# A change to a kernel

A Trainium2 kernel in raw Bass. Each change is traced through the code before it is run; then its result is given, and at the end why.

## The inputs

From the reference program:

~~~python
kernel_name = 'mk_adj_preln_d2_adj_r2_c40eba'
_drawn_inputs = setup_inputs
def setup_inputs(seed: int=0):
    np.random.seed(seed)
    _w = jnp.asarray
    def _rec_inputs():
        import jax
        import jax.numpy as jnp
        _gk = jax.random.key(seed)
        x = -0.0002037 + 1 * jax.random.normal(jax.random.fold_in(_gk, 1), (5000, 128), jnp.float32)
        _a = jax.random.bernoulli(jax.random.fold_in(_gk, 2), 0.0032, (5000, 5000))
        _af = _a.astype(jnp.float32)
        adj = _af
        return (x, adj)
    x, adj = _rec_inputs()
    def _L0_gnn_setup():
        import jax, jax.numpy as jnp
        import numpy as np
        N = 5000
        F = 128
        C = 16
        AL = 0.1
        EPS = 1e-12
        key = jax.random.key(seed)
        k1, k2, k3, k4 = jax.random.split(key, 4)
        A = (jax.random.uniform(k1, (N, N)) > 0.99).astype(jnp.float32)
        x = jax.random.normal(k2, (N, F), dtype=jnp.float32)
        h0 = jax.random.normal(k3, (N, F), dtype=jnp.float32)
        labels = jax.random.randint(k4, (N,), 0, C)
        y = jax.nn.one_hot(labels, C, dtype=jnp.float32)
        return {'input': x, 'A': A, 'h0': h0, 'y': y}
    _L0_gnn_all = _L0_gnn_setup()
    _L0_gnn_in = {k: v for k, v in _L0_gnn_all.items() if k in ('h0', 'y')}
    del _L0_gnn_all
    def _L1_gnn_setup():
        import jax, jax.numpy as jnp
        import numpy as np
        N = 4096
        D = 128
        ALPHA = 0.2
        NEG_INF = -9000000000000000.0
        key = jax.random.key(seed)
        k1, k2, k3, k4, k5, k6 = jax.random.split(key, 6)
        inputs = jax.random.normal(k1, (N, D), dtype=jnp.float32)
        adj = (jax.random.uniform(k2, (N, N)) < 32.0 / N).astype(jnp.float32)
        adj = jnp.maximum(adj, jnp.eye(N, dtype=jnp.float32))
        cmt_weight = jax.random.uniform(k3, (N, 1), dtype=jnp.float32)
        W = jax.random.normal(k4, (D, D), dtype=jnp.float32) * (1.0 / np.sqrt(D))
        a1 = jax.random.normal(k5, (D, 1), dtype=jnp.float32) * 0.1
        a2 = jax.random.normal(k6, (D, 1), dtype=jnp.float32) * 0.1
        return {'inputs': inputs, 'adj': adj, 'cmt_weight': cmt_weight, 'W': W, 'a1': a1, 'a2': a2}
    _L1_gnn_all = _L1_gnn_setup()
    _L1_gnn_in = {k: v for k, v in _L1_gnn_all.items() if k in ('cmt_weight', 'W', 'a1', 'a2')}
    del _L1_gnn_all
    return {'x': x, 'adj': adj, 'L0_gnn_h0': _L0_gnn_in['h0'], 'L0_gnn_y': _L0_gnn_in['y'], 'L1_gnn_cmt_weight': _L1_gnn_in['cmt_weight'], 'L1_gnn_W': _L1_gnn_in['W'], 'L1_gnn_a1': _L1_gnn_in['a1'], 'L1_gnn_a2': _L1_gnn_in['a2']}
def setup_inputs(seed=0):
    import zlib
    import numpy as np
    out = dict(_drawn_inputs(seed))
    spreads = {}
    factors = {'L1_gnn_a1': 3.676}
    for name, (base, spread) in spreads.items():
        noise = np.random.default_rng([zlib.crc32(name.encode()), seed]).standard_normal(out[name].shape)
        drawn = base * np.exp(spread * noise) if base else spread * noise
        out[name] = jnp.asarray(drawn.astype(out[name].dtype))
    for name, factor in factors.items():
        out[name] = (out[name] * factor).astype(out[name].dtype)
    return out
~~~

## The kernel

This version passes the check below. Parts that the changes do not touch are left out, as marked.

~~~python
from contextlib import ExitStack
import concourse.bass as bass
from concourse import mybir
ALU = mybir.AluOpType
ACT = mybir.ActivationFunctionType
F32 = mybir.dt.float32
F16 = mybir.dt.float16
BF16 = mybir.dt.bfloat16
U8 = mybir.dt.uint8
AX = mybir.AxisListType
RMAX = bass.bass_isa.ReduceOp.max
P = 128
N = 5000
F = 128
C = 16
GROUPS = 10
GR = N // GROUPS
T = 4
ST = (GR - P) // (T - 1)
DUP = P - ST
NT = GROUPS * T
GW = T * P
HALF = GROUPS // 2
EVAC_S = 3
SLOTS = 5
EPS = 1e-5
L1_EPS = 1e-12
H_SCALE = 1024.0
B_SCALE = 16384.0
SLOPE = 0.2
MIX = 0.9
PAIRS = NT // 2
F1 = F + 1
TW = 2 * F1 + 1
HT_STEPS, WH_STEPS = (26, 28), (30, 32)
def graph_layers(nc, x, adj, h0, y, w, a1, a2, out, spill, f1_dram):
    with ExitStack() as ctx:
        def sb(name, shape, dt=F32):
            return ctx.enter_context(nc.sbuf_tensor(name, shape, dt))
        def sem(name):
            return ctx.enter_context(nc.semaphore(name))
        mask = sb("mask", [P, HALF, NT, GW], U8)
        xs = sb("xs", [P, NT, F])
# ... lines 44 to 52 left out
        const = sb("const", [P, 8])
        rec = sb("rec", [P, T])
        den = sb("den", [P, 2, T])
        arena = sb("arena", [P, 20620])
        def at(lo, n, dt=F32):
            v = arena[:, lo:lo + n]
            return v if dt == F32 else v.bitcast(dt)
        hm = at(0, NT * TW, F16).rearrange("p (k c) -> p k c", k=NT)
        wh = at(0, NT * TW).rearrange("p (k c) -> p k c", k=NT)[:, :, F1:TW]
# ... lines 62 to 65 left out
        za = at(18944, 1024).rearrange("p (s t c) -> p s t c", s=2, t=T)
        zb = za[:, 0]
        hT = at(19968, 512)
        h0buf = hT.rearrange("p (t c) -> p t c", t=T)
        ystage = at(12920, NT * C).rearrange("p (k c) -> p k c", k=NT)
        wraw = at(13640, F)
        wT = at(13840, F)
# ... lines 73 to 78 left out
        raw_b = at(17016, T * 4 * F1).rearrange("p (t m h c) -> p t m h c", t=T, m=2, h=2)
        nf2, bcol, dcol, bwc, dwc, sc, ac, cc = (at(19576 + NT * i, NT) for i in range(8))
        mw, hsb, f1t = (at(19900 + P * i, P) for i in range(3))
        pm, gm, sm, hs1 = at(20290, 2), at(20294, 2), at(20298, 8), at(20308, 1)
        f12 = at(20480, 2 * NT)
        f1c, f2c = f12[:, 0:NT], f12[:, NT:2 * NT]
        hsum, top = at(20560, 3 * GROUPS), at(20590, 2 * GROUPS)
        sums_a = stage[:, 0:T * (F + F1)].rearrange("p (t c) -> p t c", t=T)
        sums_b = raw_b[:, :, :, 0, :]
        zs = stage[:, :].rearrange("p (t m c) -> p t m c", t=T, m=2)
        ps = ctx.enter_context(nc.psum_tensor("ps", [P, 8, 512], F32))
        bT = [ps[:, b, :].bitcast(BF16)[:, 0:GW] for b in (0, 1)]
# ... lines 91 to 93 left out
        acc_b = ps[:, :, 0:2 * F1].rearrange("p (t m) c -> p t m c", m=2)
# ... lines 95 to 97 left out
        dve_step, pool_step = sem("dve_step"), sem("pool_step")
# ... lines 99 to 101 left out
        za_set, za_split, h_set = sem("za_set"), sem("za_split"), sem("h_set")
        h0_in, h0_added = sem("h0_in"), sem("h0_added")
        adj_in = [sem(f"adj_in{i}") for i in range(SLOTS)]
        blk_t, blk_y = sem("blk_t"), sem("blk_y")
        mask_set, g_set = sem("mask_set"), sem("g_set")
        group_done, staged_a, summed_a = sem("group_done"), sem("staged_a"), sem("summed_a")
        x1_set, spilled = sem("x1_set"), sem("spilled")
# ... lines 109 to 112 left out
        hsb_set, mean_raw, mw_set = sem("hsb_set"), sem("mean_raw"), sem("mw_set")
        pm_set, gm_set, sm_set, bd_set = sem("pm_set"), sem("gm_set"), sem("sm_set"), sem("bd_set")
        row_set, ac_set, bw_set = sem("row_set"), sem("ac_set"), sem("bw_set")
        zx_set, zx_hi, xm_set = sem("zx_set"), sem("zx_hi"), sem("xm_set")
        reloaded, v_set = sem("reloaded"), sem("v_set")
        mp_set, mn_set, m_used = sem("mp_set"), sem("mn_set"), sem("m_used")
        tile_done, evac_s, evac_v = sem("tile_done"), sem("evac_s"), sem("evac_v")
        num_b, rec_b, stage_free = sem("num_b"), sem("rec_b"), sem("stage_free")
        prep, top_set = sem("prep"), sem("top_set")
        out_ready, out_done, relu_turn = sem("out_ready"), sem("out_done"), sem("relu_turn")
        dve_turn, f12_set = sem("dve_turn"), sem("f12_set")
        def rows(src, row0, width, col0=0, ncols=None):
            v = src[bass.ds(row0, GR), :] if not isinstance(row0, int) else src[row0:row0 + GR, :]
            return bass.AP(tensor=v.tensor, offset=v.offset + col0,
                           ap=[[width, P], [ST * width, T], [1, ncols or width]])
        def of_turn(q):
            return (q + HALF) % GROUPS
        def dsn(i, n):
            return slice(i, i + n) if isinstance(i, int) else bass.ds(i, n)
        def one(v, i):
            return v[:, dsn(i, 1)].rearrange("p k c -> p (k c)")
        block = ctx.enter_context(nc.Block())
        @block.sync
        def _(sp):
            def load_f1(q):
                flat = f1_dram[of_turn(q) * T:(of_turn(q) + 1) * T, :]
                sp.dma_start(f1b[:, q % HALF * GW:(q % HALF + 1) * GW],
                             bass.AP(tensor=flat.tensor, offset=flat.offset, ap=[[0, P], [1, GW]])
                             ).then_inc(f1_in, 16)
            for g in range(GROUPS):
                sp.dma_start(xs[:, g * T:(g + 1) * T, :], rows(x, g * GR, F)).then_inc(x_in[g], 16)
            for g in range(GROUPS):
                if g:
                    sp.wait_ge(h0_added, g)
                sp.dma_start(h0buf, rows(h0, g * GR, F)).then_inc(h0_in, 16)
            for s in range(HALF):
                sp.wait_ge(mask_set, (s + 1) * NT)
                sp.dma_start(spill[s], mask[:, s].rearrange("p k c -> p (k c)")).then_inc(spilled, 16)
                sp.wait_ge(spilled, (s + 1) * 16)
            sp.wait_ge(f1t_set, 1)
            sp.dma_start(f1_dram, f1t[0:NT, :]).then_inc(f1_out, 16)
            sp.wait_ge(f1_out, 16)
            load_f1(0)
            for q in range(1, HALF):
                sp.wait_ge(f1_in, q * 16)
                load_f1(q)
            for q in range(GROUPS):
                if q < HALF:
                    sp.wait_ge(v_set, (q + 1) * PAIRS)
                    sp.dma_start(mask[:, q].rearrange("p k c -> p (k c)"), spill[q]).then_inc(reloaded, 16)
                    sp.wait_ge(f1_in, (q + HALF) * 16)
                    load_f1(q + HALF)
                    sp.wait_ge(reloaded, (q + 1) * 16)
                if q == HALF - 1:
                    done = range(HALF)
                elif q >= HALF:
                    done = (q,)
                else:
                    done = ()
                for d in done:
                    sp.wait_ge(out_ready, d + 1)
                    g = (d + HALF) % GROUPS
                    o = out[g * GR:(g + 1) * GR, :]
                    sp.dma_start(bass.AP(tensor=o.tensor, offset=o.offset,
                                         ap=[[F, ST], [ST * F, T], [1, F]]),
                                 xs[0:ST, g * T:(g + 1) * T, :]).then_inc(out_done, 16)
                    sp.dma_start(out[g * GR + T * ST:(g + 1) * GR, :], xs[ST:P, g * T + T - 1, :]
                                 ).then_inc(out_done, 16)
            sp.wait_ge(out_done, 16 * 2 * GROUPS)
        @block.gpsimd
        def _(pool):
# ... lines 184 to 188 left out
            for i, done in ((ident, ident_set), (identb, identb_set)):
                nc.gpsimd.affine_select(out=i[:], in_=i[:], compare_op=ALU.not_equal, fill=1.0,
                                        base=0, pattern=[[-1, P]], channel_multiplier=1).then_inc(done, 1)
            pool.wait_ge(yt_raw, GROUPS)
            pool.wait_ge(wx_set, 2)
            def load(g, i):
                pool.dma_start(abuf[:, i % SLOTS], rows(adj, g * GR, N, i * GR, GR)
                               ).then_inc(adj_in[i % SLOTS], 16)
            def add_parts(p):
                pool.wait_ge(staged_a, p * 2 + 2)
                nc.gpsimd.tensor_tensor(sums_a[:, :, 0:F], sums_a[:, :, 0:F], sums_a[:, :, F1:F + F1],
                                        ALU.add).then_inc(summed_a, 1)
            for i in range(SLOTS):
                load(0, i)
            with pool.Fori(0, GROUPS - 1) as g:
                for i in range(GROUPS):
                    pool.wait_ge(blk_t, g * NT + (i + 1) * T)
                    load(g if i + SLOTS < GROUPS else g + 1, (i + SLOTS) % GROUPS)
                add_parts(g)
            for i in range(SLOTS):
                pool.wait_ge(blk_t, (GROUPS - 1) * NT + (i + 1) * T)
                load(GROUPS - 1, i + SLOTS)
            add_parts(GROUPS - 1)
            pool.wait_ge(pm_set, 2)
            nc.gpsimd.partition_all_reduce(gm, pm, P, RMAX).then_inc(gm_set, 1)
            pool.wait_ge(bw_set, 1)
            for c in range(GROUPS):
                if c:
                    pool.wait_ge(xm_set, c)
                for m, colv in enumerate((bwc, dwc)):
                    nc.gpsimd.tensor_tensor(
                        zs[:, :, m, :], wh[:, c * T:(c + 1) * T, 0:F1],
                        colv[:, c * T:(c + 1) * T].unsqueeze(2).to_broadcast([P, T, F1]),
                        ALU.mult).then_inc(zx_set, 1)
            pool.sem_inc(stage_free, 1)
            pool.wait_ge(ac_set, 2)
            pool.wait_ge(mw_set, 1)
            with pool.Fori(0, GROUPS) as q:
                pool.wait_ge(evac_s, q * EVAC_S + EVAC_S)
                pool.wait_ge(evac_v, q + 1)
                g4 = of_turn(q) * T
                nc.gpsimd.tensor_tensor(sums_b, sums_b, raw_b[:, :, :, 1, :], ALU.add
                                        ).then_inc(pool_step, 1)
                pool.wait_ge(pool_step, q * 7 + 3)
                for m, colv in enumerate((ac, cc)):
                    nc.gpsimd.tensor_tensor(
                        sums_b[:, :, m, :], sums_b[:, :, m, :],
                        colv[:, bass.ds(g4, T)].unsqueeze(2).to_broadcast([P, T, F1]),
                        ALU.mult).then_inc(pool_step, 1)
                pool.wait_ge(pool_step, q * 7 + 5)
                nc.gpsimd.tensor_tensor(sums_b[:, :, 0, :], sums_b[:, :, 0, :], sums_b[:, :, 1, :],
                                        ALU.add).then_inc(num_b, 1)
                pool.wait_ge(rec_b, q + 1)
                nc.gpsimd.tensor_tensor(sums_b[:, :, 1, 0:F], mw.unsqueeze(1).to_broadcast([P, T, F]),
                                        den[:, 0, :].unsqueeze(2).to_broadcast([P, T, F]), ALU.mult
                                        ).then_inc(pool_step, 1)
                pool.wait_ge(pool_step, q * 7 + 6)
                nc.gpsimd.tensor_tensor(sums_b[:, :, 0, 0:F], sums_b[:, :, 0, 0:F],
                                        sums_b[:, :, 1, 0:F], ALU.add).then_inc(pool_step, 1)
                pool.wait_ge(pool_step, q * 7 + 7)
                nc.gpsimd.tensor_tensor(sums_b[:, :, 0, 0:F], sums_b[:, :, 0, 0:F],
                                        rec[:].unsqueeze(2).to_broadcast([P, T, F]), ALU.mult
                                        ).then_inc(pool_step, 1)
                pool.wait_ge(pool_step, q * 7 + 8)
                pool.sem_inc(relu_turn, 1)
                nc.gpsimd.tensor_scalar(sums_b[:, :, 0, 0:F], sums_b[:, :, 0, 0:F], 0.0, None, ALU.max
                                        ).then_inc(pool_step, 1)
                pool.wait_ge(pool_step, q * 7 + 9)
                xg = xs[:, bass.ds(g4, T), :]
                nc.gpsimd.tensor_tensor(xg, xg, sums_b[:, :, 0, 0:F], ALU.add).then_inc(out_ready, 1)
                pool.wait_ge(out_ready, q + 1)
                pool.sem_inc(stage_free, 1)
        @block.tensor
        def _(pe):
            pe.wait_ge(ident_set, 1)
# ... lines 264 to 312 left out
            def group_a(g, first=False, final=False):
                for k in range(NT):
                    ahead = (g if k + 2 < NT else g + 1, (k + 2) % NT)
                    going = not (final and k + 2 >= NT)
                    if not first:
                        if k - 1 in HT_STEPS:
                            pe.wait_ge(ht_set, g * 2 + (HT_STEPS.index(k - 1) - 1))
                        if k - 1 in WH_STEPS:
                            pe.wait_ge(wh_out, g * 2 + (WH_STEPS.index(k - 1) - 1))
                    if going:
                        fill(*ahead)
                    if not first and k in (*HT_STEPS, *WH_STEPS):
                        pe.wait_ge(mask_set, g * NT + (k + 2))
                        if k in HT_STEPS:
                            transpose_h(g - 1, HT_STEPS.index(k))
                        else:
                            project(g - 1, WH_STEPS.index(k))
                    if k == 0 and not first:
                        pe.wait_ge(g_set, g * NT + (k + 1))
                        labels(*ahead)
                    add(g, k, first)
                    if going and (k or first):
                        labels(*ahead)
# ... lines 336 to 356 left out
            def turn(q, first=False):
                for p in range(PAIRS):
                    if first and p % 2 == 0:
                        pe.wait_ge(xm_set, p // 2 + 1)
                    pe.wait_ge(mp_set, q * PAIRS + (p + 1))
                    pe.wait_ge(mn_set, q * PAIRS + (p + 1))
                    for t in range(T):
                        if p == 0 and not first:
                            if t < EVAC_S:
                                pe.wait_ge(evac_s, q * EVAC_S + (t + 1 - EVAC_S))
                            else:
                                pe.wait_ge(evac_v, q)
                        for j in range(2):
                            k = 2 * p + j
                            for m, src in enumerate((mpos, mneg)):
                                last = nc.tensor.matmul(
                                    acc_b[:, t, m, :], src[:, p % 2, j, t * P:(t + 1) * P],
                                    xm[:, k, m].rearrange("p h c -> p (h c)"),
                                    start=(k == 0), stop=(k == NT - 1))
                        if p == PAIRS - 1:
                            last.then_inc(tile_done, 1)
                    if p < PAIRS - 1:
                        last.then_inc(m_used, 1)
                    else:
                        pe.wait_ge(tile_done, q * T + T)
                        pe.sem_inc(m_used, 1)
# ... lines 383 to 386 left out
        def _(act):
# ... lines 388 to 414 left out
            def deviation(p):
                act.wait_ge(var1_set, p + 1)
                nc.scalar.activation(inv[:, dsn(p * T, T)], mv[:, dsn(p * T, T), 1], ACT.Sqrt,
                                     bias=const[:, 0:1]).then_inc(std1_set, 1)
# ... lines 419 to 427 left out
            def group_a(g, first=False, over=False):
                for k in range(NT):
                    if k == 0 and over:
                        act.wait_ge(spilled, g * 16 - 16 * (HALF - 1))
                    act.wait_ge(blk_t, g * NT + (k + 1))
                    nc.scalar.activation(mask[:, dsn(g % HALF, 1), k, :].rearrange("p s c -> p (s c)"),
                                         bT[k % 2], ACT.Copy, scale=2.0).then_inc(mask_set, 1)
                    if first and k % T == 1 and k // T + 1 < GROUPS:
                        split_h(k // T + 1)
                    if not first:
                        if k == 1:
                            stage_a(g - 1)
                        if k == 17:
                            deviation(g - 1)
                        if k - 2 in HT_STEPS:
                            relu_h(g - 1, HT_STEPS.index(k - 2))
                        if k - 2 in WH_STEPS:
                            collect(g - 1, WH_STEPS.index(k - 2))
# ... lines 446 to 450 left out
                group_a(g, over=True)
            stage_a(GROUPS - 1)
            deviation(GROUPS - 1)
            act.wait_ge(ht_raw, 2 * GROUPS)
            for part in range(2):
                relu_h(GROUPS - 1, part)
            for part in range(2):
                collect(GROUPS - 1, part, bY[part])
            act.wait_ge(f1t_raw, 1)
            nc.scalar.copy(f1t[0:NT, :], ps[0:NT, 0, 0:P]).then_inc(f1t_set, 1)
            act.wait_ge(sm_set, 2)
            nc.scalar.activation(bcol, f2c, ACT.Exp, bias=sm[:, 0:1]).then_inc(bd_set, 1)
            nc.scalar.activation(dcol, f2c, ACT.Exp, bias=sm[:, 1:2], scale=SLOPE).then_inc(bd_set, 1)
            def hi_features(c):
                act.wait_ge(zx_set, 2 * c + 2)
                nc.scalar.copy(xm[:, c * T:(c + 1) * T, :, 0, :], zs).then_inc(zx_hi, 1)
            def positive(q, p, first):
                act.wait_ge(v_set, q * PAIRS + (p + 1))
                if p >= 2 or not first:
                    act.wait_ge(m_used, q * PAIRS + (p - 1))
                nc.scalar.activation(mpos[:, p % 2], vbuf[:, p % 4], ACT.Relu, bias=const[:, 1:2]
                                     ).then_inc(mp_set, 1)
            def evacuate(q):
                act.wait_ge(stage_free, q + 1)
                for t in range(EVAC_S):
                    act.wait_ge(tile_done, q * T + (t + 1))
                    nc.scalar.copy(raw_b[:, t].rearrange("p m h c -> p m (h c)"), acc_b[:, t]
                                   ).then_inc(evac_s, 1)
            def turn(q, first=False):
                for p in range(PAIRS):
                    positive(q, p, first)
                    if p == 0 and not first:
                        evacuate(q - 1)
                    if first and p % 2 == 0 and p // 2 + 1 < GROUPS:
                        hi_features(p // 2 + 1)
                    if first and p == 1:
                        act.wait_ge(row_set, 2)
                        nc.scalar.activation(ac, ac, ACT.Exp).then_inc(ac_set, 1)
                        nc.scalar.activation(cc, cc, ACT.Exp).then_inc(ac_set, 1)
            hi_features(0)
            turn(0, first=True)
            with act.Fori(1, GROUPS) as q:
                turn(q)
            evacuate(GROUPS - 1)
        @block.vector
        def _(dve):
            step = [0]
            def chain(ins):
                step[0] += 1
                ins.then_inc(dve_step, 1)
                dve.wait_ge(dve_step, step[0])
            chain(nc.vector.memset(hm[:, :, F:F1], 1.0))
            nc.vector.memset(hm[0:DUP].rearrange("p (g t) c -> p g t c", t=T)[:, :, 1:T, F], 0.0)
# ... lines 504 to 521 left out
            chain(nc.vector.memset(inv[0:DUP].rearrange("p (g t) -> p g t", t=T)[:, :, 1:T], 0.0))
            def normalise(dst, g, tiles=range(T)):
                for t in tiles:
                    k = g * T + t
                    last = nc.vector.tensor_scalar(dst[:, t, :], one(xs, k), mv[:, dsn(k, 1), 0],
                                                   inv[:, dsn(k, 1)], ALU.subtract, ALU.mult)
                return last
            def low_h(c):
                dve.wait_ge(za_split, 2 * c + 2)
                hg = hm[:, c * T:(c + 1) * T]
                nc.vector.tensor_tensor(hg[:, :, F1:F + F1], za[:, c % 2], hg[:, :, 0:F], ALU.subtract
                                        ).then_inc(h_set, 1)
                if c + 1 < GROUPS:
                    if c:
                        dve.wait_ge(h_set, c)
                    normalise(za[:, (c + 1) % 2], c + 1).then_inc(za_set, 1)
            def add_h0(c):
                dve.wait_ge(h0_in, 16 * (c + 1))
                dve.wait_ge(za_set, c + 1)
                xg = xs[:, c * T:(c + 1) * T, :]
                nc.vector.scalar_tensor_tensor(
                    xg.rearrange("p t c -> p (t c)"), hT, 1.0 - MIX, xg.rearrange("p t c -> p (t c)"),
                    ALU.mult, ALU.add).then_inc(h0_added, 1)
            def recip(p):
                dve.wait_ge(staged_a, p * 2 + 2)
                nc.vector.tensor_scalar(rec[:], sums_a[:, :, F], L1_EPS, H_SCALE / MIX, ALU.max, ALU.mult
                                        ).then_inc(prep, 1)
            def recip2(p):
                dve.wait_ge(prep, p * PREP + 1)
                nc.vector.reciprocal(rec[:], rec[:]).then_inc(prep, 1)
            def update(p, t):
                if t == 0:
                    dve.wait_ge(prep, p * PREP + 2)
                    dve.wait_ge(summed_a, p + 1)
                xk = one(xs, p * T + t)
                nc.vector.scalar_tensor_tensor(xk, sums_a[:, t, 0:F], rec[:, t:t + 1], xk,
                                               ALU.mult, ALU.add).then_inc(x1_set, 1)
            def moments(p, t):
                dve.wait_ge(x1_set, p * T + (t + 1))
                dve.sem_inc(dve_turn, 1)
                nc.vector.bn_stats(stats1[:, t, :], one(xs, p * T + t)).then_inc(prep, 1)
            def gather(p):
                dve.wait_ge(prep, p * PREP + 6)
# ... lines 565 to 580 left out
            NEWTON = (
# ... lines 582 to 587 left out
            PREP = 12
# ... lines 589 to 594 left out
            def sum_h(p, part):
# ... lines 596 to 599 left out
                if part:
                    last = nc.vector.tensor_reduce(hsum[:, dsn(p * 3 + 2, 1)], hv[:, 0, 0:DUP], AX.X,
                                                   ALU.add)
                last.then_inc(hs_set, 1)
            def largest(p, part):
                dve.wait_ge(wh_out, p * 2 + (part + 1))
                nc.vector.tensor_reduce(top[:, dsn(p * 2 + part, 1)], wh[:, dsn(p * T + 2 * part, 2), 0:F],
                                        AX.XY, ALU.max, apply_absolute_value=True).then_inc(top_set, 1)
            PARTS = {
                3: lambda p: recip(p), 4: lambda p: recip2(p),
                5: lambda p: update(p, 0), 6: lambda p: update(p, 1),
                7: lambda p: update(p, 2), 8: lambda p: update(p, 3),
                9: lambda p: moments(p, 0), 10: lambda p: moments(p, 1),
# ... lines 613 to 619 left out
            }
            def group_a(g, first=False):
                for k in range(NT):
                    if first and k % T == 0 and k:
                        low_h(k // T)
                    dve.wait_ge(mask_set, g * NT + (k + 1))
                    dve.wait_ge(blk_y, g * NT + (k + 1))
                    m = mask[:, dsn(g % HALF, 1), k, :].rearrange("p s c -> p (s c)")
                    nc.vector.scalar_tensor_tensor(gbuf[:, k % 4, :], m, 0.5, bY[k % 2],
                                                   ALU.mult, ALU.mult).then_inc(g_set, 1)
                    if first and k % T == 2:
                        add_h0(k // T)
                    if not first and k in PARTS:
                        PARTS[k](g - 1)
            normalise(za[:, 0], 0).then_inc(za_set, 1)
            low_h(0)
            group_a(0, first=True)
            with dve.Fori(1, GROUPS) as g:
                group_a(g)
# ... lines 639 to 641 left out
            nc.vector.tensor_copy(f12.rearrange("p (c k) -> p c k", c=2),
                                  wh[:, :, F:F + 2].rearrange("p k c -> p c k")).then_inc(f12_set, 1)
            dve.wait_ge(hs_set, 2 * GROUPS)
            dve.wait_ge(top_set, 2 * GROUPS)
# ... lines 646 to 664 left out
            nc.vector.tensor_scalar(bwc, bcol, sm[:, 3:4], B_SCALE, ALU.mult, ALU.mult)
            nc.vector.tensor_scalar(dwc, dcol, sm[:, 3:4], B_SCALE, ALU.mult, ALU.mult).then_inc(bw_set, 1)
            dve.wait_ge(mean_raw, 1)
            nc.vector.tensor_scalar(mw, ps[:, 2, 0:F], sm[:, 3:4], None, ALU.mult).then_inc(mw_set, 1)
            def low_features(c):
                dve.wait_ge(zx_hi, c + 1)
                xg = xm[:, c * T:(c + 1) * T]
                nc.vector.tensor_tensor(xg[:, :, :, 1, :], zs, xg[:, :, :, 0, :], ALU.subtract
                                        ).then_inc(xm_set, 1)
            DEN = step[0]
            def reciprocals_b(q):
                dve.wait_ge(num_b, q + 1)
                d = sums_b[:, :, 0, F]
                nc.vector.tensor_scalar(den[:, 0, :], d, 0.0, None, ALU.is_equal).then_inc(dve_step, 1)
                dve.wait_ge(dve_step, q * 3 + (DEN + 1))
                nc.vector.tensor_tensor(den[:, 1, :], d, den[:, 0, :], ALU.add).then_inc(dve_step, 1)
                dve.wait_ge(dve_step, q * 3 + (DEN + 2))
                nc.vector.reciprocal(den[:, 1, :], den[:, 1, :]).then_inc(dve_step, 1)
                dve.wait_ge(dve_step, q * 3 + (DEN + 3))
                nc.vector.tensor_scalar(rec[:], den[:, 1, :], sm[:, 2:3], None, ALU.mult).then_inc(rec_b, 1)
            def evacuate(q):
                dve.wait_ge(stage_free, q + 1)
                dve.wait_ge(tile_done, q * T + T)
                nc.vector.tensor_copy(raw_b[:, T - 1].rearrange("p m h c -> p m (h c)"), acc_b[:, T - 1]
                                      ).then_inc(evac_v, 1)
            def compare(q, p, first):
                if p >= 4 or not first:
                    dve.wait_ge(mp_set, q * PAIRS + (p - 3))
                    dve.wait_ge(mn_set, q * PAIRS + (p - 3))
                for j in range(2):
                    k = 2 * p + j
                    m = mask[:, dsn(q % HALF, 1), k, :].rearrange("p s c -> p (s c)")
                    last = nc.vector.scalar_tensor_tensor(
                        vbuf[:, p % 4, j, :], f1b[:, dsn(q % HALF * GW, GW)], nf2[:, k:k + 1], m,
                        ALU.is_gt, ALU.add)
                last.then_inc(v_set, 1)
            def negative(q, p, first):
                dve.wait_ge(v_set, q * PAIRS + (p + 1))
                if p >= 2 or not first:
                    dve.wait_ge(m_used, q * PAIRS + (p - 1))
                nc.vector.tensor_scalar(mneg[:, p % 2], vbuf[:, p % 4], 2.0, None, ALU.is_equal
                                        ).then_inc(mn_set, 1)
            def turn(q, first=False, back=False):
                for p in range(PAIRS + 1):
                    if p == 0 and back:
                        dve.wait_ge(reloaded, q * 16 - 16 * (HALF - 1))
                    if p == 0 and not first:
                        dve.wait_ge(f1_in, q * 16 + 16)
                    if first and p % 2 == 0 and p < PAIRS:
                        low_features(p // 2)
                    if first and p == 0:
                        dve.wait_ge(f1_in, 16)
                    if p < PAIRS:
                        compare(q, p, first)
                    if p == 2 and not first:
                        evacuate(q - 1)
                    if p == 6 and not first:
                        reciprocals_b(q - 1)
                    if p > 0:
                        negative(q, p - 1, first)
            turn(0, first=True)
            with dve.Fori(1, HALF) as q:
                turn(q)
            with dve.Fori(HALF, GROUPS) as q:
                turn(q, back=True)
            evacuate(GROUPS - 1)
            reciprocals_b(GROUPS - 1)
_INS = ["x", "adj", "L0_gnn_h0", "L0_gnn_y", "L1_gnn_W", "L1_gnn_a1", "L1_gnn_a2"]
def kernel(**inputs):
    import numpy as _np
# ... lines 735 to 738 left out
    for name in _INS:
        a = _np.ascontiguousarray(inputs[name])
        arrays[f"in_{name}_dram"] = a
        args.append(nc.dram_tensor(f"in_{name}_dram", a.shape, mybir.dt.from_np(a.dtype),
                                   kind="ExternalInput").ap())
    out = nc.dram_tensor("out_0_dram", (N, F), F32, kind="ExternalOutput").ap()
    spill = nc.dram_tensor("mask_spill", (HALF, P, NT * GW), U8, kind="Internal").ap()
    f1_dram = nc.dram_tensor("f1_row", (NT, P), F32, kind="Internal").ap()
# ... lines 747 to 750 left out
~~~

## The check

Each version is built for the chip and then run in the instruction-level simulator with its race detector on. The run must end, and the outputs must be finite and agree with the reference within bounds. A version can fail by a data race, a semaphore race, a deadlock, NaN or inf, wrong values, a read of memory that it has not written, or a refusal by the build. The simulator fills memory that was never written with NaN and refuses most reads of bytes that still belong to an earlier tile.

## Change 1, to the kernel above

~~~diff
--- before.py
+++ after.py
@@ -21,7 +21,6 @@
 NT = GROUPS * T
 GW = T * P
 HALF = GROUPS // 2
-EVAC_S = 3
 SLOTS = 5
 EPS = 1e-5
 L1_EPS = 1e-12
@@ -66,7 +65,7 @@
         za = at(18944, 1024).rearrange("p (s t c) -> p s t c", s=2, t=T)
         zb = za[:, 0]
         hT = at(19968, 512)
-        h0buf = hT.rearrange("p (t c) -> p t c", t=T)
+        h0buf = za[:, 1]
         ystage = at(12920, NT * C).rearrange("p (k c) -> p k c", k=NT)
         wraw = at(13640, F)
         wT = at(13840, F)
@@ -84,7 +83,7 @@
         f1c, f2c = f12[:, 0:NT], f12[:, NT:2 * NT]
         hsum, top = at(20560, 3 * GROUPS), at(20590, 2 * GROUPS)
         sums_a = stage[:, 0:T * (F + F1)].rearrange("p (t c) -> p t c", t=T)
-        sums_b = raw_b[:, :, :, 0, :]
+        num = raw_b[:, :, 0, 0, :]
         zs = stage[:, :].rearrange("p (t m c) -> p t m c", t=T, m=2)
         ps = ctx.enter_context(nc.psum_tensor("ps", [P, 8, 512], F32))
         bT = [ps[:, b, :].bitcast(BF16)[:, 0:GW] for b in (0, 1)]
@@ -116,10 +115,11 @@
         zx_set, zx_hi, xm_set = sem("zx_set"), sem("zx_hi"), sem("xm_set")
         reloaded, v_set = sem("reloaded"), sem("v_set")
         mp_set, mn_set, m_used = sem("mp_set"), sem("mn_set"), sem("m_used")
-        tile_done, evac_s, evac_v = sem("tile_done"), sem("evac_s"), sem("evac_v")
-        num_b, rec_b, stage_free = sem("num_b"), sem("rec_b"), sem("stage_free")
+        tile_done, evac, fin = sem("tile_done"), sem("evac"), sem("fin")
+        none_set, mean_in, rec_b = sem("none_set"), sem("mean_in"), sem("rec_b")
+        relu_set, stage_free = sem("relu_set"), sem("stage_free")
         prep, top_set = sem("prep"), sem("top_set")
-        out_ready, out_done, relu_turn = sem("out_ready"), sem("out_done"), sem("relu_turn")
+        out_ready, out_done = sem("out_ready"), sem("out_done")
         dve_turn, f12_set = sem("dve_turn"), sem("f12_set")
         def rows(src, row0, width, col0=0, ncols=None):
             v = src[bass.ds(row0, GR), :] if not isinstance(row0, int) else src[row0:row0 + GR, :]
@@ -144,11 +144,14 @@
             for g in range(GROUPS):
                 if g:
                     sp.wait_ge(h0_added, g)
+                else:
+                    sp.wait_ge(h_set, GROUPS)
                 sp.dma_start(h0buf, rows(h0, g * GR, F)).then_inc(h0_in, 16)
-            for s in range(HALF):
-                sp.wait_ge(mask_set, (s + 1) * NT)
-                sp.dma_start(spill[s], mask[:, s].rearrange("p k c -> p (k c)")).then_inc(spilled, 16)
-                sp.wait_ge(spilled, (s + 1) * 16)
+                if g < HALF:
+                    sp.wait_ge(mask_set, (g + 1) * NT)
+                    sp.dma_start(spill[g], mask[:, g].rearrange("p k c -> p (k c)")
+                                 ).then_inc(spilled, 16)
+                    sp.wait_ge(spilled, (g + 1) * 16)
             sp.wait_ge(f1t_set, 1)
             sp.dma_start(f1_dram, f1t[0:NT, :]).then_inc(f1_out, 16)
             sp.wait_ge(f1_out, 16)
@@ -198,9 +201,21 @@
                 pool.wait_ge(staged_a, p * 2 + 2)
                 nc.gpsimd.tensor_tensor(sums_a[:, :, 0:F], sums_a[:, :, 0:F], sums_a[:, :, F1:F + F1],
                                         ALU.add).then_inc(summed_a, 1)
+            def low_h(c):
+                pool.wait_ge(za_split, 2 * c + 2)
+                hg = hm[:, c * T:(c + 1) * T]
+                nc.gpsimd.tensor_tensor(hg[:, :, F1:F + F1], za[:, c % 2], hg[:, :, 0:F], ALU.subtract
+                                        ).then_inc(h_set, 1)
             for i in range(SLOTS):
                 load(0, i)
-            with pool.Fori(0, GROUPS - 1) as g:
+            low_h(0)
+            for i in range(GROUPS):
+                if i + 1 < GROUPS:
+                    low_h(i + 1)
+                pool.wait_ge(blk_t, (i + 1) * T)
+                load(0 if i + SLOTS < GROUPS else 1, (i + SLOTS) % GROUPS)
+            add_parts(0)
+            with pool.Fori(1, GROUPS - 1) as g:
                 for i in range(GROUPS):
                     pool.wait_ge(blk_t, g * NT + (i + 1) * T)
                     load(g if i + SLOTS < GROUPS else g + 1, (i + SLOTS) % GROUPS)
@@ -211,53 +226,6 @@
             add_parts(GROUPS - 1)
             pool.wait_ge(pm_set, 2)
             nc.gpsimd.partition_all_reduce(gm, pm, P, RMAX).then_inc(gm_set, 1)
-            pool.wait_ge(bw_set, 1)
-            for c in range(GROUPS):
-                if c:
-                    pool.wait_ge(xm_set, c)
-                for m, colv in enumerate((bwc, dwc)):
-                    nc.gpsimd.tensor_tensor(
-                        zs[:, :, m, :], wh[:, c * T:(c + 1) * T, 0:F1],
-                        colv[:, c * T:(c + 1) * T].unsqueeze(2).to_broadcast([P, T, F1]),
-                        ALU.mult).then_inc(zx_set, 1)
-            pool.sem_inc(stage_free, 1)
-            pool.wait_ge(ac_set, 2)
-            pool.wait_ge(mw_set, 1)
-            with pool.Fori(0, GROUPS) as q:
-                pool.wait_ge(evac_s, q * EVAC_S + EVAC_S)
-                pool.wait_ge(evac_v, q + 1)
-                g4 = of_turn(q) * T
-                nc.gpsimd.tensor_tensor(sums_b, sums_b, raw_b[:, :, :, 1, :], ALU.add
-                                        ).then_inc(pool_step, 1)
-                pool.wait_ge(pool_step, q * 7 + 3)
-                for m, colv in enumerate((ac, cc)):
-                    nc.gpsimd.tensor_tensor(
-                        sums_b[:, :, m, :], sums_b[:, :, m, :],
-                        colv[:, bass.ds(g4, T)].unsqueeze(2).to_broadcast([P, T, F1]),
-                        ALU.mult).then_inc(pool_step, 1)
-                pool.wait_ge(pool_step, q * 7 + 5)
-                nc.gpsimd.tensor_tensor(sums_b[:, :, 0, :], sums_b[:, :, 0, :], sums_b[:, :, 1, :],
-                                        ALU.add).then_inc(num_b, 1)
-                pool.wait_ge(rec_b, q + 1)
-                nc.gpsimd.tensor_tensor(sums_b[:, :, 1, 0:F], mw.unsqueeze(1).to_broadcast([P, T, F]),
-                                        den[:, 0, :].unsqueeze(2).to_broadcast([P, T, F]), ALU.mult
-                                        ).then_inc(pool_step, 1)
-                pool.wait_ge(pool_step, q * 7 + 6)
-                nc.gpsimd.tensor_tensor(sums_b[:, :, 0, 0:F], sums_b[:, :, 0, 0:F],
-                                        sums_b[:, :, 1, 0:F], ALU.add).then_inc(pool_step, 1)
-                pool.wait_ge(pool_step, q * 7 + 7)
-                nc.gpsimd.tensor_tensor(sums_b[:, :, 0, 0:F], sums_b[:, :, 0, 0:F],
-                                        rec[:].unsqueeze(2).to_broadcast([P, T, F]), ALU.mult
-                                        ).then_inc(pool_step, 1)
-                pool.wait_ge(pool_step, q * 7 + 8)
-                pool.sem_inc(relu_turn, 1)
-                nc.gpsimd.tensor_scalar(sums_b[:, :, 0, 0:F], sums_b[:, :, 0, 0:F], 0.0, None, ALU.max
-                                        ).then_inc(pool_step, 1)
-                pool.wait_ge(pool_step, q * 7 + 9)
-                xg = xs[:, bass.ds(g4, T), :]
-                nc.gpsimd.tensor_tensor(xg, xg, sums_b[:, :, 0, 0:F], ALU.add).then_inc(out_ready, 1)
-                pool.wait_ge(out_ready, q + 1)
-                pool.sem_inc(stage_free, 1)
         @block.tensor
         def _(pe):
             pe.wait_ge(ident_set, 1)
@@ -362,10 +330,7 @@
                     pe.wait_ge(mn_set, q * PAIRS + (p + 1))
                     for t in range(T):
                         if p == 0 and not first:
-                            if t < EVAC_S:
-                                pe.wait_ge(evac_s, q * EVAC_S + (t + 1 - EVAC_S))
-                            else:
-                                pe.wait_ge(evac_v, q)
+                            pe.wait_ge(evac, q * T + (t + 1 - T))
                         for j in range(2):
                             k = 2 * p + j
                             for m, src in enumerate((mpos, mneg)):
@@ -451,6 +416,7 @@
                 group_a(g, over=True)
             stage_a(GROUPS - 1)
             deviation(GROUPS - 1)
+            nc.scalar.activation(const[:, 2:3], const[:, 0:1], ACT.Exp)
             act.wait_ge(ht_raw, 2 * GROUPS)
             for part in range(2):
                 relu_h(GROUPS - 1, part)
@@ -462,7 +428,15 @@
             nc.scalar.activation(bcol, f2c, ACT.Exp, bias=sm[:, 0:1]).then_inc(bd_set, 1)
             nc.scalar.activation(dcol, f2c, ACT.Exp, bias=sm[:, 1:2], scale=SLOPE).then_inc(bd_set, 1)
             def hi_features(c):
-                act.wait_ge(zx_set, 2 * c + 2)
+                if c:
+                    act.wait_ge(xm_set, c)
+                for t in range(T):
+                    for m, colv in enumerate((bwc, dwc)):
+                        k = c * T + t
+                        last = nc.scalar.activation(zs[:, t, m, :], wh[:, k, 0:F1], ACT.Copy,
+                                                    scale=colv[:, k:k + 1])
+                last.then_inc(zx_set, 1)
+                act.wait_ge(zx_set, c + 1)
                 nc.scalar.copy(xm[:, c * T:(c + 1) * T, :, 0, :], zs).then_inc(zx_hi, 1)
             def positive(q, p, first):
                 act.wait_ge(v_set, q * PAIRS + (p + 1))
@@ -472,26 +446,52 @@
                                      ).then_inc(mp_set, 1)
             def evacuate(q):
                 act.wait_ge(stage_free, q + 1)
-                for t in range(EVAC_S):
+                g4 = of_turn(q) * T
+                for t in range(T):
                     act.wait_ge(tile_done, q * T + (t + 1))
-                    nc.scalar.copy(raw_b[:, t].rearrange("p m h c -> p m (h c)"), acc_b[:, t]
-                                   ).then_inc(evac_s, 1)
+                    for m, factor in enumerate((ac, cc)):
+                        last = nc.scalar.activation(raw_b[:, t, m].rearrange("p h c -> p (h c)"),
+                                                    acc_b[:, t, m, :], ACT.Copy,
+                                                    scale=factor[:, dsn(g4 + t, 1)])
+                    last.then_inc(evac, 1)
+            def edgeless(q):
+                act.wait_ge(none_set, q + 1)
+                for t in range(T):
+                    last = nc.scalar.activation(raw_b[:, t, 1, 0, 0:F], mw, ACT.Copy,
+                                                scale=den[:, 0, t:t + 1])
+                last.then_inc(mean_in, 1)
+            def divide(q):
+                act.wait_ge(rec_b, q + 1)
+                for t in range(T):
+                    last = nc.scalar.activation(raw_b[:, t, 0, 0, 0:F], raw_b[:, t, 0, 0, 0:F],
+                                                ACT.Relu, scale=rec[:, t:t + 1])
+                last.then_inc(relu_set, 1)
             def turn(q, first=False):
                 for p in range(PAIRS):
                     positive(q, p, first)
-                    if p == 0 and not first:
-                        evacuate(q - 1)
+                    if not first:
+                        if p == 0:
+                            act.wait_ge(ac_set, 2)
+                            evacuate(q - 1)
+                        if p == 6:
+                            act.wait_ge(mw_set, 1)
+                            edgeless(q - 1)
+                        if p == 9:
+                            divide(q - 1)
                     if first and p % 2 == 0 and p // 2 + 1 < GROUPS:
                         hi_features(p // 2 + 1)
                     if first and p == 1:
                         act.wait_ge(row_set, 2)
                         nc.scalar.activation(ac, ac, ACT.Exp).then_inc(ac_set, 1)
                         nc.scalar.activation(cc, cc, ACT.Exp).then_inc(ac_set, 1)
+            act.wait_ge(bw_set, 1)
             hi_features(0)
             turn(0, first=True)
             with act.Fori(1, GROUPS) as q:
                 turn(q)
             evacuate(GROUPS - 1)
+            edgeless(GROUPS - 1)
+            divide(GROUPS - 1)
         @block.vector
         def _(dve):
             step = [0]
@@ -526,22 +526,10 @@
                     last = nc.vector.tensor_scalar(dst[:, t, :], one(xs, k), mv[:, dsn(k, 1), 0],
                                                    inv[:, dsn(k, 1)], ALU.subtract, ALU.mult)
                 return last
-            def low_h(c):
-                dve.wait_ge(za_split, 2 * c + 2)
-                hg = hm[:, c * T:(c + 1) * T]
-                nc.vector.tensor_tensor(hg[:, :, F1:F + F1], za[:, c % 2], hg[:, :, 0:F], ALU.subtract
-                                        ).then_inc(h_set, 1)
-                if c + 1 < GROUPS:
-                    if c:
-                        dve.wait_ge(h_set, c)
-                    normalise(za[:, (c + 1) % 2], c + 1).then_inc(za_set, 1)
-            def add_h0(c):
-                dve.wait_ge(h0_in, 16 * (c + 1))
-                dve.wait_ge(za_set, c + 1)
-                xg = xs[:, c * T:(c + 1) * T, :]
-                nc.vector.scalar_tensor_tensor(
-                    xg.rearrange("p t c -> p (t c)"), hT, 1.0 - MIX, xg.rearrange("p t c -> p (t c)"),
-                    ALU.mult, ALU.add).then_inc(h0_added, 1)
+            def rows_0(c):
+                if c >= 2:
+                    dve.wait_ge(h_set, c - 1)
+                normalise(za[:, c % 2], c).then_inc(za_set, 1)
             def recip(p):
                 dve.wait_ge(staged_a, p * 2 + 2)
                 nc.vector.tensor_scalar(rec[:], sums_a[:, :, F], L1_EPS, H_SCALE / MIX, ALU.max, ALU.mult
@@ -549,8 +537,14 @@
             def recip2(p):
                 dve.wait_ge(prep, p * PREP + 1)
                 nc.vector.reciprocal(rec[:], rec[:]).then_inc(prep, 1)
+            def add_h0(p):
+                dve.wait_ge(h0_in, p * 16 + 16)
+                xg = xs[:, dsn(p * T, T), :].rearrange("p t c -> p (t c)")
+                nc.vector.scalar_tensor_tensor(xg, h0buf.rearrange("p t c -> p (t c)"), 1.0 - MIX, xg,
+                                               ALU.mult, ALU.add).then_inc(h0_added, 1)
             def update(p, t):
                 if t == 0:
+                    dve.wait_ge(h0_added, p + 1)
                     dve.wait_ge(prep, p * PREP + 2)
                     dve.wait_ge(summed_a, p + 1)
                 xk = one(xs, p * T + t)
@@ -606,7 +600,7 @@
                 nc.vector.tensor_reduce(top[:, dsn(p * 2 + part, 1)], wh[:, dsn(p * T + 2 * part, 2), 0:F],
                                         AX.XY, ALU.max, apply_absolute_value=True).then_inc(top_set, 1)
             PARTS = {
-                3: lambda p: recip(p), 4: lambda p: recip2(p),
+                2: lambda p: add_h0(p), 3: lambda p: recip(p), 4: lambda p: recip2(p),
                 5: lambda p: update(p, 0), 6: lambda p: update(p, 1),
                 7: lambda p: update(p, 2), 8: lambda p: update(p, 3),
                 9: lambda p: moments(p, 0), 10: lambda p: moments(p, 1),
@@ -620,19 +614,17 @@
             }
             def group_a(g, first=False):
                 for k in range(NT):
-                    if first and k % T == 0 and k:
-                        low_h(k // T)
+                    if first and k % T == 0 and k // T + 2 < GROUPS:
+                        rows_0(k // T + 2)
                     dve.wait_ge(mask_set, g * NT + (k + 1))
                     dve.wait_ge(blk_y, g * NT + (k + 1))
                     m = mask[:, dsn(g % HALF, 1), k, :].rearrange("p s c -> p (s c)")
                     nc.vector.scalar_tensor_tensor(gbuf[:, k % 4, :], m, 0.5, bY[k % 2],
                                                    ALU.mult, ALU.mult).then_inc(g_set, 1)
-                    if first and k % T == 2:
-                        add_h0(k // T)
                     if not first and k in PARTS:
                         PARTS[k](g - 1)
-            normalise(za[:, 0], 0).then_inc(za_set, 1)
-            low_h(0)
+            rows_0(0)
+            rows_0(1)
             group_a(0, first=True)
             with dve.Fori(1, GROUPS) as g:
                 group_a(g)
@@ -671,22 +663,45 @@
                 xg = xm[:, c * T:(c + 1) * T]
                 nc.vector.tensor_tensor(xg[:, :, :, 1, :], zs, xg[:, :, :, 0, :], ALU.subtract
                                         ).then_inc(xm_set, 1)
-            DEN = step[0]
-            def reciprocals_b(q):
-                dve.wait_ge(num_b, q + 1)
-                d = sums_b[:, :, 0, F]
-                nc.vector.tensor_scalar(den[:, 0, :], d, 0.0, None, ALU.is_equal).then_inc(dve_step, 1)
-                dve.wait_ge(dve_step, q * 3 + (DEN + 1))
-                nc.vector.tensor_tensor(den[:, 1, :], d, den[:, 0, :], ALU.add).then_inc(dve_step, 1)
-                dve.wait_ge(dve_step, q * 3 + (DEN + 2))
-                nc.vector.reciprocal(den[:, 1, :], den[:, 1, :]).then_inc(dve_step, 1)
-                dve.wait_ge(dve_step, q * 3 + (DEN + 3))
-                nc.vector.tensor_scalar(rec[:], den[:, 1, :], sm[:, 2:3], None, ALU.mult).then_inc(rec_b, 1)
-            def evacuate(q):
-                dve.wait_ge(stage_free, q + 1)
-                dve.wait_ge(tile_done, q * T + T)
-                nc.vector.tensor_copy(raw_b[:, T - 1].rearrange("p m h c -> p m (h c)"), acc_b[:, T - 1]
-                                      ).then_inc(evac_v, 1)
+            FIN = 5
+            def add_sums(q):
+                dve.wait_ge(evac, q * T + T)
+                nc.vector.tensor_tensor(raw_b[:, :, 0], raw_b[:, :, 0], raw_b[:, :, 1], ALU.add
+                                        ).then_inc(fin, 1)
+            def add_low(q):
+                dve.wait_ge(fin, q * FIN + 1)
+                nc.vector.tensor_tensor(num, num, raw_b[:, :, 0, 1, :], ALU.add).then_inc(fin, 1)
+            def edgeless(q):
+                dve.wait_ge(fin, q * FIN + 2)
+                nc.vector.tensor_scalar(den[:, 0, :], num[:, :, F], 0.0, None, ALU.is_equal
+                                        ).then_inc(none_set, 1)
+            def whole(q):
+                dve.wait_ge(none_set, q + 1)
+                nc.vector.tensor_tensor(den[:, 1, :], num[:, :, F], den[:, 0, :], ALU.add
+                                        ).then_inc(fin, 1)
+            def invert(q):
+                dve.wait_ge(fin, q * FIN + 3)
+                nc.vector.reciprocal(den[:, 1, :], den[:, 1, :]).then_inc(fin, 1)
+            def scale_rec(q):
+                dve.wait_ge(fin, q * FIN + 4)
+                nc.vector.tensor_scalar(rec[:], den[:, 1, :], sm[:, 2:3], None, ALU.mult).then_inc(fin, 1)
+            def add_mean(q):
+                dve.wait_ge(mean_in, q + 1)
+                dve.wait_ge(fin, q * FIN + 5)
+                nc.vector.tensor_tensor(num[:, :, 0:F], num[:, :, 0:F], raw_b[:, :, 1, 0, 0:F], ALU.add
+                                        ).then_inc(rec_b, 1)
+            def result(q):
+                dve.wait_ge(relu_set, q + 1)
+                xg = xs[:, dsn(of_turn(q) * T, T), :]
+                nc.vector.tensor_tensor(xg, xg, num[:, :, 0:F], ALU.add).then_inc(out_ready, 1)
+            def free_stage(q):
+                dve.wait_ge(out_ready, q + 1)
+                dve.sem_inc(stage_free, 1)
+            RESULT = {
+                2: lambda q: add_sums(q), 3: lambda q: add_low(q), 4: lambda q: edgeless(q),
+                5: lambda q: whole(q), 6: lambda q: invert(q), 7: lambda q: scale_rec(q),
+                8: lambda q: add_mean(q), 12: lambda q: result(q), 14: lambda q: free_stage(q),
+            }
             def compare(q, p, first):
                 if p >= 4 or not first:
                     dve.wait_ge(mp_set, q * PAIRS + (p - 3))
@@ -710,25 +725,24 @@
                         dve.wait_ge(reloaded, q * 16 - 16 * (HALF - 1))
                     if p == 0 and not first:
                         dve.wait_ge(f1_in, q * 16 + 16)
-                    if first and p % 2 == 0 and p < PAIRS:
-                        low_features(p // 2)
                     if first and p == 0:
                         dve.wait_ge(f1_in, 16)
                     if p < PAIRS:
                         compare(q, p, first)
-                    if p == 2 and not first:
-                        evacuate(q - 1)
-                    if p == 6 and not first:
-                        reciprocals_b(q - 1)
+                    if first and p % 2 == 0 and p < PAIRS:
+                        low_features(p // 2)
+                    if not first and p in RESULT:
+                        RESULT[p](q - 1)
                     if p > 0:
                         negative(q, p - 1, first)
             turn(0, first=True)
+            dve.sem_inc(stage_free, 1)
             with dve.Fori(1, HALF) as q:
                 turn(q)
             with dve.Fori(HALF, GROUPS) as q:
                 turn(q, back=True)
-            evacuate(GROUPS - 1)
-            reciprocals_b(GROUPS - 1)
+            for p in sorted(RESULT):
+                RESULT[p](GROUPS - 1)
 _INS = ["x", "adj", "L0_gnn_h0", "L0_gnn_y", "L1_gnn_W", "L1_gnn_a1", "L1_gnn_a2"]
 def kernel(**inputs):
     import numpy as _np
~~~

### Trace

1. The diff in order.
   - Constants and views: `EVAC_S` goes; `h0buf` moves from `hT` to `za[:, 1]`; `sums_b` becomes `num = raw_b[:, :, 0, 0, :]`.
   - Semaphores: `evac_s`, `evac_v`, `num_b`, `relu_turn` go; `evac`, `fin`, `none_set`, `mean_in`, `relu_set` come.
   - Sync: h0 loads start after `h_set` 10 and alternate with the spills.
   - GpSimd: gains `low_h`, peels group 0, loses the zx products and the turn loop.
   - PE: waits on `evac`.
   - ScalarE: a lone Exp into `const[:, 2:3]`, the zs products, scaled evacuation, `edgeless`, `divide`.
   - VectorE: `rows_0`, `add_h0` in `PARTS[2]`, `RESULT` steps, `low_features` after `compare`, `sem_inc(stage_free)`.

2. Addresses of `h0buf`. `za` covers arena words 18944 to 19968, so `za[:, 1]` is 19456 to 19968. Printed neighbours there are `nf2`... (19576 to 19896) and `mw` (19900 to 20028), both written after the group loop. `zb` is `za[:, 0]`, so rows of groups 1 to 9 do not touch it. `raw_b` ends at 17016 + 2064 = 19080. The views in lines 62 to 65 and 73 to 78 are left out. No printed overlap in time.

3. Does an h0 load overwrite live normalised rows? Load 0 waits `h_set` 10. Each `low_h(c)` waits `za_split` 2c+2 and increments once, so 10 means both halves of `za` were split and subtracted. Load g then waits `h0_added` g. `add_h0(p)` waits `h0_in` 16p+16. Ordered both ways.

4. `rows_0`. Trips 0 and 1 fill the two halves; trip 2 at k=0 waits `h_set` 1, meaning `low_h(0)` has read half 0; trip 3 at k=4 waits 2; trip 9 at k=28 waits 8. `low_h(7)` is the eighth; it needs `split_h(7)` at ScalarE k=25, which needs `blk_t` 26. By k=28 on VectorE that is already reached. The bodies of `split_h` and `add` are left out; `za_set` and `h_set` keep one increment per group.

5. Could GpSimd block its own loads? At i=0 it runs `low_h(1)`, needing ScalarE k=1, hence `blk_t` 2 from block 0, already loaded. At i=5 it needs `low_h(6)`, ScalarE k=21, block 5, loaded at i=0. At i=8, `low_h(9)` needs k=33, block 8, loaded at i=3. Loads issued are (0,5) to (0,9), then (1,0) to (1,4), as the old loop did; `Fori(1, GROUPS - 1)` continues at 2. No cycle.

6. Spill order. For g=0: load, `mask_set` 40, spill, `spilled` 16. For g=1, `h0_added` 1 comes from group 1, k=2. Spill 4 follows `h0_added` 4 (group 4) and `mask_set` 200; ScalarE group 9 needs `spilled` 80, group 5 only 16. h0 load 9 waits `h0_added` 9, in group 9; `add_h0(9)` belongs to the tail in left-out lines 639 to 641, where the other `PARTS` must also run. `update` waits `h0_added` p+1, so h0 enters before the running sum.

7. zs products on ScalarE. `bw_set` 1 is waited; wh, bwc and dwc were guarded by the same wait on GpSimd. Eight Copies with `[P, 1]` scale, one increment, a wait for c+1, then the hi copy. ScalarE is strict FIFO per the Trainium skill's PSUM page, and the last increment covers the eight. For c≥1, `xm_set` c shows `low_features(c-1)` has read zs. Legality: its ScalarE page allows per-partition scale.

8. Deadlock in turn 0? VectorE p=0 runs `compare(0)`, then `low_features(0)` on `zx_hi` 1, given by `hi_features(0)`. ScalarE then does `positive(0)` and `hi_features(1)` on `xm_set` 1. At p=4 `low_features(2)` needs `hi_features(2)`, behind `positive(2)` on `m_used` 1, which needs `negative(0)` at p=1. At p=18, `hi_features(9)` sits behind `positive(16)` on `m_used` 15, needing `negative(14)` at p=15 and `xm_set` 8 at p=14. It runs.

9. Lone Exp. It reads `const[:, 0:1]` and writes column 2. Printed readers use columns 0 and 1 only; the definition lines near `const` are left out. The result feeds nothing printed.

10. PSUM. Accumulator (t, m) has its own bank. ScalarE reads bank pair t after `tile_done` 4q+t+1, and increments `evac` on the second read. PE turn q waits `evac` 4q+t-3: for q=1 values 1, 2, 3, 4; for q=9 values 33 to 36. VectorE no longer reads these banks in the turns. No bank conflict.

11. `evacuate` index: q=1 trip handles turn 0, `g4` = 5·4 = 20; the last, turn 9, has (14 % 10)·4 = 16. `ac` and `cc` are complete by `ac_set` 2, a ScalarE self-wait. The register-offset scale operand is new in printed ScalarE code; `dsn` slices serve as VectorE scalars in `normalise`. The Trainium skill names no ban on it.

12. Finish chain for q: `add_sums` takes fin to 5q+1, `add_low` 5q+2, `edgeless` sets none_set q+1, `whole` 5q+3, `invert` 5q+4, `scale_rec` 5q+5. Waits read 5q+1, +2, none_set, +3, +4, +5. For q=9 the last is 50. Every dependent read has a wait. Sum: ac·hi + cc·hi, plus the same for low, equals the old (hi+lo)·factor sum.

13. Does the mean write hit raw data still being read? `raw_b[:, t, 1, 0]` was read by `add_sums`; ScalarE waits `none_set`, issued after fin 5q+2. `add_mean` waits `mean_in` and fin 5q+5. `divide` waits `rec_b`, so `rec` is final too. Relu(scale·x) equals multiply then max. `result` waits `relu_set`; the next `scale_rec` and `den` writes follow that wait, so both buffers are reusable.

14. `stage_free`: 1 after turn 0, then `free_stage(0..8)` gives 10; `evacuate(9)` needs 10. Each increment after the first follows `out_ready`, closing `raw_b` reuse.

15. Cycle in a middle turn, q=5: VectorE p=2 needs `evac` 20, behind `positive(5,0)` and `tile_done` 20 only. p=8 needs `mean_in` 5, behind `positive(6)` on `m_used` 105, PE pair 4, `negative(4)` at p=5. p=12 needs `relu_set` 5, behind `positive(9)` on `m_used` 108, `negative(7)` at p=8. The output DMA at sync q=4 waits `out_ready` 5, given in this turn at p=12; `reloaded` 16 and `f1_in` 96 were issued at sync q=0. Clear. The final tail runs evacuate, edgeless, divide against sorted `RESULT`, without a cycle.

16. Weighing: no fault found. The riskiest new access is the h0 DMA into `za[:, 1]`, closed by `sp.wait_ge(h_set, GROUPS)`; next is the reuse of `raw_b`, closed by `dve.wait_ge(out_ready, q + 1)`. Residual doubt lies in left-out arena views and the register-offset ScalarE scale. The forecast is that it passes.

Verdict before the run: it passes the check (chance of passing: 84 in 100).

### Result

The version passed the check.

## Why change 1 passed

A near version failed with a data race:

~~~text
RaceCondition: Single-core race (core 0)
WRITE(arena) without proper synchronization with prior op READ(arena) which is Activation instruction #523, but this WRITE is only synchronized with Activation instructions through #518.
Prior Instruction I-3548 : ACT Activation out=[dt.float32@stage_set+129:[[1032, 128], [1, 129]]] in=[dt.float32@arena_set+129:[[20620, 128], [1, 129]], 0, dt.float32@arena_set+19736:[[20620, 128], [1, 1]], 0] func=ActivationFunctionType.Copy 
[cut]
~~~

From that version to this one:

~~~diff
--- before.py
+++ after.py
@@ -485,4 +485,5 @@
                         nc.scalar.activation(ac, ac, ACT.Exp).then_inc(ac_set, 1)
                         nc.scalar.activation(cc, cc, ACT.Exp).then_inc(ac_set, 1)
+            act.wait_ge(bw_set, 1)
             hi_features(0)
             turn(0, first=True)
~~~

The weakest place is the move of the zs products from GpSimd to ScalarE. They read `bwc` and `dwc`, which VectorE writes just before `.then_inc(bw_set, 1)`. In the old kernel GpSimd ran `pool.wait_ge(bw_set, 1)` before its products, and ScalarE reached them only through `zx_set`. The change removes that wait along with the block, and the new `hi_features` has no wait of its own for the columns. The line that keeps it right is `act.wait_ge(bw_set, 1)` before `hi_features(0)`.

The near version lacks only that line. The message names the prior read as a ScalarE Copy, I-3548, with output `stage_set+129` and scale at arena word 19736. The columns start at 19576 + 40·i, so index 4, `dwc`, starts at 19736. The output is `zs[:, 0, 1, :]`: t = 0, m = 1. ScalarE could read `dwc` before VectorE wrote it. The reported write was ordered only after Activation instruction #518, while the read is #523. The message as cut does not name the writer.

The rule comes from the code and the message. The skill's overview agrees: engines run in parallel and order only through semaphores. The near version on a chip: not run.

The trace in hindsight. The forecast was right. Step 7 decided it: "`bw_set` 1 is waited" names the new wait and sees that GpSimd held it before, though it gives it one clause, and step 16 ranks the h0 DMA and `raw_b` reuse above it. Two side remarks are inexact and change nothing. In step 5 `Fori(1, GROUPS - 1)` starts at group 1 and its next load is (1,5), not one of group 2. In step 15 `evac` 20 is not behind `positive(5,0)` and `tile_done` 20 only: `evacuate(4)` also waits `stage_free` 5, which `free_stage(3)` gives in turn 4 at p=14.

The precedent in step 11 is weak: the printed `normalise` calls pass only Python integers, so `dsn` gives plain slices there. The pass settles the register-offset ScalarE scale for build and simulator only. Steps 2, 4, 6 and 9 leaned on left-out lines (arena views, `split_h`, the tail, `const`); the pass shows no simulator fault from them.

To carry over. When products move from one engine to another, list the waits in the deleted block and check that the new engine itself is ordered after the writer of every operand, scale columns included, before its first read.
